# A change to a kernel

A Trainium2 kernel in raw Bass. Each change is traced through the code before it is run; then its result is given, and at the end why.

## The inputs

From the reference program:

~~~python
kernel_name = 'mk_xattn_ffn_d1_seqx_r4_1ac5d1'
~~~

The reference program's inputs, by name, type and shape:

~~~text
x: float32 [8, 256, 512]
ctx_2048: float32 [8, 256, 512]
_lenS2: int32 [8]
L0_xattn_w_q: float32 [512, 512]
L0_xattn_b_q: float32 [512]
L0_xattn_w_k: float32 [512, 512]
L0_xattn_b_k: float32 [512]
L0_xattn_w_v: float32 [512, 512]
L0_xattn_b_v: float32 [512]
L0_xattn_w_k_img: float32 [512, 512]
L0_xattn_b_k_img: float32 [512]
L0_xattn_w_v_img: float32 [512, 512]
L0_xattn_b_v_img: float32 [512]
L0_xattn_w_o: float32 [512, 512]
L0_xattn_b_o: float32 [512]
L0_xattn_g_q: float32 [512]
L0_xattn_g_k: float32 [512]
L0_xattn_g_k_img: float32 [512]
L0_ffn_router_weight: float32 [8, 512]
L0_ffn_router_bias: float32 [8]
L0_ffn_gate_up_proj: float32 [8, 512, 1024]
L0_ffn_gate_up_proj_bias: float32 [8, 1024]
L0_ffn_down_proj: float32 [8, 512, 512]
L0_ffn_down_proj_bias: float32 [8, 512]
~~~

## The kernel

This version passes the check below. Parts that the changes do not touch are left out, as marked.

~~~python
from contextlib import ExitStack
import numpy as np
import concourse.bass as bass
from concourse import mybir
F32 = mybir.dt.float32
F32R = mybir.dt.float32r
BF16 = mybir.dt.bfloat16
U32 = mybir.dt.uint32
I32 = mybir.dt.int32
ALU = mybir.AluOpType
ACT = mybir.ActivationFunctionType
AX = mybir.AxisListType.X
B = 8
S = 256
D = 512
NH = 16
HD = 32
C = 4
NE = 8
T = 2048
LN_EPS = 1e-5
RMS_EPS = 1e-6
SCALE = 1.0 / float(np.sqrt(np.float32(HD)))
ALPHA = 1.702
LIMIT = 7.0
NT = 23
ER = 2048
RW = 520
SKIP = 4096
TR = NE * ER // 128
GW = 2048
DW = 2056
def program(nc, x, ctxT, wqkvo, bias, bd3, rwT, wga, wgb, wd, cst, cm, out):
    qs = [nc.dram_tensor(f"qs{b}", (2, HD, NH * S), F32, kind="Internal").ap() for b in range(B)]
    ks = [nc.dram_tensor(f"ks{b}", (2, HD, NH * S), F32, kind="Internal").ap() for b in range(B)]
    vs = [nc.dram_tensor(f"vs{b}", (128, 2 * D), F32, kind="Internal").ap() for b in range(B)]
    hb = nc.dram_tensor("hb", (T, RW), F32, kind="Internal").ap()
    slot = nc.dram_tensor("slot", ((TR + 1) * 128, 1), F32, kind="Internal").ap()
    with ExitStack() as top:
        queues = {n: [] for n in ("tensor", "vector", "scalar", "gpsimd", "sync")}
        done = {n: top.enter_context(nc.semaphore(f"done_{n}")) for n in ("tensor", "vector", "scalar", "gpsimd")}
        count = {n: 0 for n in done}
        dsem = {}
        dcount = {}
        def op(eng, fn, *waits):
            count[eng] += 1
            queues[eng].append((fn, [w for w in waits if w is not None], done[eng], 1))
            return (done[eng], count[eng])
        def pe(fn, *waits):
            return op("tensor", fn, *waits)
        def dve(fn, *waits):
            return op("vector", fn, *waits)
        def act(fn, *waits):
            return op("scalar", fn, *waits)
        def pool(fn, *waits):
            return op("gpsimd", fn, *waits)
        def dma(eng, key, fn, *waits):
            if key not in dsem:
                dsem[key] = top.enter_context(nc.semaphore(f"d_{key}"))
                dcount[key] = 0
            dcount[key] += 16
            queues[eng].append((fn, [w for w in waits if w is not None], dsem[key], 16))
            return (dsem[key], dcount[key])
        def load(key, dst, src, *waits, eng="sync"):
            return dma(eng, key, lambda e: e.dma_start(dst, src), *waits)
        def sb(ctx, name, shape, dt=F32, side=None):
            return ctx.enter_context(nc.sbuf_tensor(name, shape, dt, side=side))
        bank = [top.enter_context(nc.psum_tensor(f"bank{i}", [128, 512], F32)) for i in range(8)]
# ... lines 69 to 86 left out
        IOTA = cmt[:, 0:32].rearrange("p (t j e) -> p t j e", t=2, j=2)
        IO8 = cmt[:, 0:8]
        EBASE = cmt[:, 32:40]
        RB = cmt[:, 40:56]
        PIDX = cmt[:, 56:57]
        MH = cmt[0:24, 57:58]
        ML = cmt[0:24, 58:59]
        TI8 = cmt[:, 136:136 + 8 * NT].rearrange("p (i e) -> p i e", e=8)
        IT8 = cmt[:, 320:320 + 8 * NT].rearrange("p (i e) -> p i e", e=8)
        TOK = cmt[:, 504:520]
        SPT = cmt[:, 60:61]
        SPR = cmt[:, 61:62]
        skips = sb(top, "skips", [128, TR + 1])
        t_skip = pool(lambda e: e.memset(skips[:], float(SKIP)))
        t_slot = load("slot", slot.rearrange("(p n) o -> p (n o)", p=128), skips[:], t_skip)
        t_run = dve(lambda e: e.tensor_copy(run[:], EBASE), t_cm)
        agenda = {}
        now = [0]
        def after(n, fn):
            agenda.setdefault(now[0] + n, []).append(fn)
        def step_on():
            now[0] += 1
            todo = agenda.setdefault(now[0], [])
            while todo:
                todo.pop(0)()
            del agenda[now[0]]
        def mm3(o, lh, ll, rh, rl):
            def emit(e):
                n = len(lh)
                last = None
                for c in range(n):
                    for j, (a, b) in enumerate(((lh[c], rh[c]), (lh[c], rl[c]), (ll[c], rh[c]))):
                        last = nc.tensor.matmul(o, a, b, start=(c == 0 and j == 0), stop=(c == n - 1 and j == 2))
                return last
            return emit
        def transposes(o, src, n, np_=128, w=128):
            def emit(e):
                for k in range(n):
                    last = nc.tensor.transpose(o[:, k * np_:(k + 1) * np_], src[:, k * w:(k + 1) * w],
                                               ident[0:np_, 0:np_])
                return last
            return emit
        def split_psum(hi, lo, src, ready, *waits):
            th = act(lambda e: e.activation(hi, src, ACT.Copy), ready, *waits)
            tl = dve(lambda e: e.tensor_tensor(lo, src, hi.bitcast(F32), ALU.subtract), th)
            return th, tl
        v_out = [None] * B
        q_out = [None] * B
        k_out = [None] * B
        wo_ctx = ExitStack()
        whi3 = sb(wo_ctx, "wohi", [128, C * D], F32R)
        wlo3 = sb(wo_ctx, "wolo", [128, C * D], F32R)
        bo = sb(wo_ctx, "bo", [128, D])
        bdh = sb(wo_ctx, "bdh", [24, D], F32R)
        bds = sb(wo_ctx, "bds", [24, D], F32R)
        qst = [sb(wo_ctx, "qst0", [128, NH, S], F32R)]
        early = ExitStack()
        wraw = [sb(early, f"wraw{i}", [128, C * D], side="right") for i in range(2)]
        bdr = sb(early, "bdr", [24, D], side="right")
        bdl = sb(early, "bdl", [24, D], side="right")
        mx = [sb(wo_ctx, f"mx{i}", [128, 2, NH]) for i in range(2)]
        st_in = {}
        st_free = [None] * 3
        v_in = {}
        vb = []
        v_free = []
        def load_values(b):
            v_in[b] = load(f"vb{b % 3}", vb[b % 3][:], vs[b], v_out[b], *st_free[b % 3], *v_free)
        def load_stacks(b, pace):
            i = b % 3
            w = list(st_free[i])
            def part(dst, src, tok, quad, plane):
                st_in[b] = load(f"st{i}", dst[i][32 * quad:32 * quad + 32, :, :].bitcast(F32)
                                .rearrange("p h n -> p (h n)"), src[b][plane], tok[b], *w)
            parts = [lambda q=q, p=p: part(qst, qs, q_out, q, p) for q, p in enumerate((0, 0, 1))] + \
                    [lambda q=q, p=p: part(kst, ks, k_out, q, p) for q, p in enumerate((0, 1, 0))]
            if b:
                parts.append(lambda: load_values(b))
            for n, fn in enumerate(parts):
                if pace:
                    after(pace * n + 1, fn)
                else:
                    fn()
        mx_t = {}
        mx_free = [[], []]
        def head(b, cb, h4):
            return h4 * 4 + cb
        def score_max(b, n, k=None):
            cb, h4 = divmod(n, 4)
            s_ = head(b, cb, h4)
            i = b % 3
            if k is None:
                k = (0, 1, 5)[(NH * b + n) % 3]
            def emit(e):
                for t in range(2):
                    last = nc.tensor.matmul(bank[k][:, t * 256:(t + 1) * 256],
                                            qst[i][0:96, s_, t * 128:(t + 1) * 128], kst[i][0:96, s_, :],
                                            start=True, stop=True)
                return last
            g = pe(emit, st_in[b], *free[k])
            def reduce():
                d_ = dve(lambda e: e.tensor_reduce(mx[b % 2][:, :, n], bank[k][:].rearrange("p (t n) -> p t n", t=2),
                                                   AX, ALU.max), g, *mx_free[b % 2])
                free[k] = [d_]
                mx_t[(b, n // 8)] = d_
            free[k] = None
            after(1, reduce)
        with ExitStack() as ctx:
            WH = [sb(ctx, f"wh{i}", [128, C * D], F32R) for i in range(3)] + [whi3]
            WL = [sb(ctx, f"wl{i}", [128, C * D], F32R) for i in range(3)] + [wlo3]
            bi = [sb(ctx, f"bi{i}", [128, D]) for i in range(5)]
            xt = [sb(ctx, f"xt{i}", [128, 2, D]) for i in range(2)]
            st6 = sb(ctx, "st6", [128, 2, 6])
            mv = sb(ctx, "mv", [128, 2, 2])
            ve = sb(ctx, "ve", [128, 2])
            rs = sb(ctx, "rs", [128, 2])
            hn = [sb(ctx, f"hn{i}", [128, D]) for i in range(2)]
            hth = [qst[0][:, 0:4, :], sb(ctx, "hth1", [128, C, S], F32R)]
            htl = [qst[0][:, 4:8, :], sb(ctx, "htl1", [128, C, S], F32R)]
            cr = [sb(ctx, f"cr{i}", [128, C * S]) for i in range(2)]
            cth = [qst[0][:, 8:12, :].rearrange("p c n -> p (c n)"), sb(ctx, "cth1", [128, C * S], F32R)]
            ctl = [qst[0][:, 12:16, :].rearrange("p c n -> p (c n)"), sb(ctx, "ctl1", [128, C * S], F32R)]
            pf = [sb(ctx, f"pf{i}", [128, D]) for i in range(4)]
            sqj = sb(ctx, "sqj", [128, D])
            ss = [sb(ctx, f"ss{i}", [128, 1]) for i in range(4)]
            sr = [sb(ctx, f"sr{i}", [128, 1]) for i in range(4)]
            qth = [sb(ctx, f"qth{i}", [128, C, S], F32R) for i in range(2)]
            qtl = [sb(ctx, f"qtl{i}", [128, C, S], F32R) for i in range(2)]
            vt = [sb(ctx, f"vt{i}", [128, 2 * D]) for i in range(2)]
            x_in = {}
            x_free = [None, None]
            c_in = {}
# ... lines 219 to 222 left out
            def load_batch(b):
                p = b % 2
                x_in[b] = load(f"x{p}", xt[p][:], x[b * S:(b + 1) * S, :].rearrange("(t p) d -> p t d", p=128), x_free[p])
                c_in[b] = load(f"c{p}", cr[p][:], ctxT[b], *c_free[p])
            load_batch(0)
            b_in = None
            w_t = {}
            def load_w(i, p, *waits):
                return load(f"w{p}", wraw[p][:], wqkvo[i], *waits)
            def split_w(i, p, ready):
                th = act(lambda e: e.activation(WH[i][:], wraw[p][:], ACT.Copy), ready)
                tl = dve(lambda e: e.tensor_tensor(WL[i][:], wraw[p][:], WH[i][:].bitcast(F32), ALU.subtract), th)
                w_t[i] = (th, tl)
                return tl
            w0 = load_w(0, 0)
            w1 = load_w(1, 1)
            for i, dst in enumerate(bi):
                b_in = load("bi", dst[:], bias[i])
            b_in = load("bi", bo[:], bias[5])
            t_bd = load("bd", bdr[:], bd3)
            load_batch(1)
# ... lines 244 to 246 left out
            def mbank():
                ring["m"] += 1
                return (ring["m"] - 1) % 4
            def tbank():
                ring["t"] += 1
                return 4 + (ring["t"] - 1) % 4
            def layer_norm(b):
                p = b % 2
                for t in range(2):
                    s_ = dve(lambda e, t=t: e.bn_stats(st6[:, t, :], xt[p][:, t, :]), x_in[b], ln_free[0])
                for t in range(2):
                    a_ = dve(lambda e, t=t: e.bn_aggr(mv[:, t, :], st6[:, t, :]), s_)
                v_ = dve(lambda e: e.tensor_scalar(ve[:], mv[:, :, 1], LN_EPS, None, ALU.add), a_)
                ln_r[0] = pool(lambda e: e.tensor_tensor(rs[:], ve[:], half[:], ALU.pow), v_, t_half)
            def ln_scale(b):
                p = b % 2
                for t in range(2):
                    n_ = dve(lambda e, t=t: e.tensor_scalar(hn[t][:], xt[p][:, t, :], mv[:, t, 0:1], rs[:, t:t + 1],
                                                            ALU.subtract, ALU.mult), ln_r[0], hn_free[t])
                    ln_t[(b, t)] = n_
                ln_free[0] = n_
                x_free[p] = n_
# ... lines 269 to 271 left out
            def ln_transposes(b):
                p = b % 2
                turned = []
                for t in range(2):
                    k = tbank()
                    g = pe(transposes(bank[k], hn[t], 4), ln_t[(b, t)], t_id, *free[k])
                    hn_free[t] = g
                    turned.append((k, g))
                def evacuate():
                    for t, (k, g) in enumerate(turned):
                        src = bank[k][:].rearrange("p (c n) -> p c n", c=4)
                        th, tl = split_psum(hth[p][:, :, t * 128:(t + 1) * 128], htl[p][:, :, t * 128:(t + 1) * 128],
                                            src, g, ht_free[p])
                        free[k] = [th, tl]
                    ht_t[b] = (th, tl)
# ... lines 287 to 289 left out
            def ctx_split(b):
                p = b % 2
                th = act(lambda e: e.activation(cth[p][:], cr[p][:], ACT.Copy), c_in[b], ct_free[p])
                tl = dve(lambda e: e.tensor_tensor(ctl[p][:], cr[p][:], cth[p][:].bitcast(F32), ALU.subtract), th)
                ct_t[b] = (th, tl)
                c_free[p] = [th, tl]
# ... lines 296 to 304 left out
            def bd_split():
                th = act(lambda e: e.activation(bdh[:], bdr[:], ACT.Copy), t_bd)
                tl = dve(lambda e: e.tensor_tensor(bdl[:], bdr[:], bdh[:].bitcast(F32), ALU.subtract), th)
                tm = dve(lambda e: e.tensor_scalar(bdl[:], bdl[:], ML, None, ALU.mult), tl, t_cm)
                return dve(lambda e: e.scalar_tensor_tensor(out=bds[:], in0=bdh[:].bitcast(F32), scalar=MH, in1=bdl[:],
                                                            op0=ALU.mult, op1=ALU.add), tm)
# ... lines 311 to 314 left out
            def project(b, kind, t):
                nonlocal units
                p = b % 2
                k = mbank()
                if kind == 0:
                    lh = [hth[p][:, c, t * 128:(t + 1) * 128] for c in range(C)]
                    ll = [htl[p][:, c, t * 128:(t + 1) * 128] for c in range(C)]
                    ready = ht_t[b]
                else:
                    lh = [cth[p][:, c * S + t * 128:c * S + (t + 1) * 128] for c in range(C)]
                    ll = [ctl[p][:, c * S + t * 128:c * S + (t + 1) * 128] for c in range(C)]
                    ready = ct_t[b]
                rh = [WH[kind][:, c * D:(c + 1) * D] for c in range(C)]
                rl = [WL[kind][:, c * D:(c + 1) * D] for c in range(C)]
                g = pe(mm3(bank[k][:], lh, ll, rh, rl), *ready, *w_t[kind], *free[k])
                if t == 1 and kind == 0:
                    ht_free[p] = g
                if t == 1 and kind == 2:
                    ct_free[p] = g
                if kind == 2:
                    def bias_v():
                        a = dve(lambda e: e.tensor_tensor(vt[p][:, t * D:(t + 1) * D], bank[k][:], bi[2][:], ALU.add),
                                g, b_in, vt_free[p])
                        free[k] = [a]
                        if t == 1:
                            vt_free[p] = v_out[b] = load(f"v{p}", vs[b], vt[p][:], a)
                    after(1, bias_v)
                    return
                u = units % 4
                units += 1
                def bias():
                    a = dve(lambda e: e.tensor_tensor(pf[u][:], bank[k][:], bi[kind][:], ALU.add), g, b_in, pf_free[u])
                    free[k] = [a]
                    s_ = act(lambda e: e.activation(sqj[:], pf[u][:], ACT.Square, accum_out=ss[u][:]), a)
                    def root():
                        m_ = dve(lambda e: e.tensor_scalar(ss[u][:], ss[u][:], 1.0 / D, RMS_EPS, ALU.mult, ALU.add), s_)
                        r_ = pool(lambda e: e.tensor_tensor(sr[u][:], ss[u][:], half[:, 0:1], ALU.pow), m_, t_half)
                        after(1, lambda: normalise(b, kind, t, u, r_))
                    after(1, root)
                after(1, bias)
            def normalise(b, kind, t, u, r_):
                n_ = dve(lambda e: e.scalar_tensor_tensor(out=pf[u][:], in0=pf[u][:], scalar=sr[u][:, 0:1],
                                                          in1=bi[3 + kind][:], op0=ALU.mult, op1=ALU.mult), r_)
                after(1, lambda: to_heads(b, kind, t, u, n_))
            def to_heads(b, kind, t, u, n_):
                k = tbank()
                g = pe(transposes(bank[k], pf[u], 4), n_, *free[k])
                pf_free[u] = g
                src = bank[k][:].rearrange("p (c n) -> p c n", c=4)
                def evacuate():
                    th, tl = split_psum(qth[kind][:, :, t * 128:(t + 1) * 128], qtl[kind][:, :, t * 128:(t + 1) * 128],
                                        src, g, qt_free[kind])
                    free[k] = [th, tl]
                    if t == 1:
                        store_heads(b, kind, th, tl)
                after(1, evacuate)
            def store_heads(b, kind, th, tl):
                dst = (qs if kind == 0 else ks)[b]
                for n, (tile, tok) in enumerate(((qth[kind], th), (qtl[kind], tl))):
                    for h4 in range(4):
                        o = dst[n].rearrange("d (h m) -> d h m", h=4)[:, h4, :]
                        i = tile[32 * h4:32 * h4 + 32, :, :].bitcast(F32).rearrange("p c n -> p (c n)")
                        z = load(f"s{kind}", o, i, tok)
                qt_free[kind] = z
                (q_out if kind == 0 else k_out)[b] = z
            one_t = []
            for b in range(B):
                for n, (kind, t) in enumerate(((0, 0), (1, 0), (2, 0), (0, 1), (1, 1), (2, 1))):
                    step_on()
                    if b == B - 1 and n == 0:
                        st_free[0] = [ht_free[0], ct_free[0], *w_t[2], *w_t[3], t_bds]
                        load_stacks(0, 0)
                        one_t.append(dve(lambda e: e.memset(kst[0][96:97, :, :].bitcast(F32), 1.0), *st_free[0]))
                    project(b, kind, t)
                    if b == B - 1 and n >= 3:
                        score_max(0, n - 3, tbank())
                    if b + 1 < B:
                        if n == 0 and b > 0:
                            load_batch(b + 1)
                        elif n == 1:
                            layer_norm(b + 1)
                        elif n == 2:
                            ln_scale(b + 1)
                            ctx_split(b + 1)
                        elif n == 3:
                            after(1, ln_transposes(b + 1))
                    if b == 0 and n == 4:
                        split_w(3, 1, w3)
                        t_bds = bd_split()
                        early.close()
                        kst = [sb(wo_ctx, "kst0", [128, NH, S], F32R, side="right")]
            for n in range(6):
                step_on()
                score_max(0, n + 3, tbank())
            step_on()
            over_a = [(done[n], count[n]) for n in ("tensor", "vector", "scalar", "gpsimd")] + \
                     [(dsem[k], dcount[k]) for k in ("s0", "s1", "v0", "v1")]
        with ExitStack() as ctx:
            qst += [sb(ctx, f"qst{i}", [128, NH, S], F32R) for i in (1, 2)]
            kst += [sb(ctx, f"kst{i}", [128, NH, S], F32R) for i in (1, 2)]
            vb += [sb(ctx, f"vb{i}", [128, 2 * D]) for i in range(3)]
            nm = [sb(ctx, f"nm{i}", [8, 2, 128]) for i in range(2)]
            pt = [sb(ctx, f"pt{i}", [128, 512]) for i in range(6)]
            rec = [sb(ctx, f"rec{i}", [128, S]) for i in range(1)]
            of = [sb(ctx, f"of{i}", [128, S]) for i in range(2)]
            oh_ = [sb(ctx, f"oh{i}", [128, C, S], F32R) for i in range(2)]
            ol_ = [sb(ctx, f"ol{i}", [128, C, S], F32R) for i in range(2)]
            xb = [sb(ctx, f"xb{i}", [128, D]) for i in range(4)]
            hr = [sb(ctx, f"hr{i}", [128, RW]) for i in range(2)]
            h2t = [sb(ctx, f"h2t{i}", [128, 512]) for i in range(2)]
            st6B = sb(ctx, "st6b", [128, 6])
            mvB = [sb(ctx, f"mvb{i}", [128, 2]) for i in range(2)]
            veB = [sb(ctx, f"veb{i}", [128, 1]) for i in range(2)]
            rsB = [sb(ctx, f"rsb{i}", [128, 1]) for i in range(2)]
            nmB = [sb(ctx, f"nmb{i}", [128, 1]) for i in range(2)]
            nm_free = [None, None]
            lg = sb(ctx, "lg", [128, 2, NE])
            m8 = sb(ctx, "m8", [128, 2, 8])
            ix = sb(ctx, "ix", [128, 2, 8], U32)
            ixf = sb(ctx, "ixf", [128, 2, 8])
            oht = sb(ctx, "oht", [128, 2, 2, NE])
            dd = sb(ctx, "dd", [128, 2])
            ee = sb(ctx, "ee", [128, 2])
            se = sb(ctx, "se", [128, 2])
            wa = sb(ctx, "wa", [128, 2])
            wb = sb(ctx, "wb", [128, 2])
            tmp8 = sb(ctx, "tmp8", [128, 2, NE])
            M = sb(ctx, "M", [128, 2, NE], BF16)
            pos = sb(ctx, "pos", [128, 2, NE])
            pr = sb(ctx, "pr", [128, 2, 2, NE])
            sl = sb(ctx, "sl", [128, 4])
            si = [sb(ctx, f"si{i}", [128, 4], U32) for i in range(2)]
            sc3 = sb(ctx, "sc3", [128, 2, 3, NE])
            s3t = sb(ctx, "s3t", [24, 256], F32R)
            ob = [sb(ctx, f"ob{i}", [128, D]) for i in range(2)]
            m_in = {}
            v_free += over_a
            st_free[1] = st_free[2] = over_a
            for i in range(1, 3):
                one_t.append(dve(lambda e, i=i: e.memset(kst[i][96:97, :, :].bitcast(F32), 1.0), *over_a))
            def send_max(b, half_):
                k = 6
                def emit(e):
                    for t in range(2):
                        last = nc.tensor.transpose(bank[k][0:8, t * 128:(t + 1) * 128],
                                                   mx[b % 2][:, t, 8 * half_:8 * half_ + 8], ident[:])
                    return last
                g = pe(emit, mx_t[(b, half_)], *free[k])
                if half_:
                    mx_free[b % 2] = [g]
                a_ = act(lambda e: e.activation(nm[half_][:].rearrange("h t n -> h (t n)"), bank[k][0:8, 0:256],
                                                ACT.Copy, scale=-1.0), g, m_in.get((b - 1, half_)), *(over_a if b == 0 else ()))
                free[k] = [a_]
                row = qst[b % 3][96:97, :, :].bitcast(F32).rearrange("p (h c) n -> p c h n", c=4)
                for j in range(2):
                    m_in[(b, half_)] = load(f"m{half_}", row[:, 2 * half_ + j, :, :],
                                            nm[half_][4 * j:4 * j + 4, :, :].rearrange("h t n -> h (t n)"), a_)
            pt_free = [None] * 6
            pt_t = {}
            pn = [0]
            def probs(b, n):
                cb, h4 = divmod(n, 4)
                s_ = head(b, cb, h4)
                i = b % 3
                k = 2 + n % 2
                u = pn[0] % 6
                pn[0] += 1
                def emit(e):
                    for t in range(2):
                        last = nc.tensor.matmul(bank[k][:, t * 256:(t + 1) * 256],
                                                kst[i][0:97, s_, t * 128:(t + 1) * 128], qst[i][0:97, s_, :],
                                                start=True, stop=True)
                    return last
                g = pe(emit, st_in[b], m_in[(b, n // 8)], one_t[b % 3], *free[k])
                a_ = act(lambda e: e.activation(pt[u][:], bank[k][:], ACT.Exp, scale=SCALE), g, pt_free[u])
                free[k] = [a_]
                pt_t[(b, n)] = (u, a_)
                return g
            o_t = {}
            of_free = [None, None]
            o_free = [None, None]
            gn = [0]
            def values(b, g4):
                k = 4
                f = gn[0] % 2
                gn[0] += 1
                us = [pt_t[(b, 4 * g4 + j)] for j in range(4)]
                def emit(e):
                    for half_ in range(2):
                        for t in range(2):
                            for j in range(4):
                                lhs = onef[:] if half_ else vb[b % 3][:, t * D + g4 * 128 + 32 * j:t * D + g4 * 128 + 32 * j + 32]
                                last = nc.tensor.matmul(bank[k][32 * j:32 * j + 32, half_ * 256:half_ * 256 + 256], lhs,
                                                        pt[us[j][0]][:, t * 256:(t + 1) * 256],
                                                        start=(t == 0), stop=(t == 1))
                    return last
                g = pe(emit, *[u[1] for u in us], v_in[b], t_onef, *free[k])
                for u in us:
                    pt_free[u[0]] = g
                free[k] = None
                rs_ = []
                def invert(a):
                    rs_.append(dve(lambda e: e.reciprocal(rec[0][:, a:a + 128], bank[k][:, 256 + a:384 + a]), g))
                def divide():
                    m_ = dve(lambda e: e.tensor_tensor(of[f][:], bank[k][:, 0:256], rec[0][:], ALU.mult), rs_[1], of_free[f])
                    free[k] = [m_]
                    h_ = act(lambda e: e.activation(oh_[b % 2][:, g4, :], of[f][:], ACT.Copy), m_, o_free[b % 2])
                    l_ = pool(lambda e: e.tensor_tensor(ol_[b % 2][:, g4, :], of[f][:], oh_[b % 2][:, g4, :].bitcast(F32),
                                                        ALU.subtract), h_, o_free[b % 2])
                    of_free[f] = l_
                    o_t[b] = (h_, l_)
                after(1, lambda: invert(0))
                after(2, lambda: invert(128))
                after(3, divide)
                return g
            xb_free = [None] * 4
            xb_in = {}
            hr_free = [None, None]
            x2_t = {}
            h2_t = {}
            ob_free = [None, None]
            base_out = []
            lg_t = {}
            def load_x(b):
                for t in range(2):
                    u = 2 * (b % 2) + t
                    z = load(f"xb{u}", xb[u][:], x[b * S + t * 128:b * S + (t + 1) * 128, :], xb_free[u],
                             *(over_a if b < 2 else ()))
                    def add_bo(t=t, u=u, z=z):
                        xb_in[(b, t)] = pool(lambda e: e.tensor_tensor(xb[u][:], xb[u][:], bo[:], ALU.add), z, b_in)
                    if b < 2:
                        add_bo()
                    else:
                        after(6, add_bo)
            def out_project(b, t):
                k = 6 + t
                lh = [oh_[b % 2][:, c, t * 128:(t + 1) * 128] for c in range(C)]
                ll = [ol_[b % 2][:, c, t * 128:(t + 1) * 128] for c in range(C)]
                rh = [whi3[:, c * D:(c + 1) * D] for c in range(C)]
                rl = [wlo3[:, c * D:(c + 1) * D] for c in range(C)]
                g = pe(mm3(bank[k][:], lh, ll, rh, rl), *o_t[b], *w_t[3], *free[k])
                if t == 1:
                    o_free[b % 2] = g
                free[k] = None
                u = 2 * (b % 2) + t
                def residual():
                    a_ = dve(lambda e: e.tensor_tensor(xb[u][:], bank[k][:], xb[u][:], ALU.add), g, xb_in[(b, t)])
                    free[k] = [a_]
                    s_ = dve(lambda e: e.bn_stats(st6B[:], xb[u][:]), a_)
                    s_ = dve(lambda e: e.bn_aggr(mvB[t][:], st6B[:]), s_, nm_free[t])
                    v_ = dve(lambda e: e.tensor_scalar(veB[t][:], mvB[t][:, 1:2], LN_EPS, None, ALU.add), s_)
                    r_ = pool(lambda e: e.tensor_tensor(rsB[t][:], veB[t][:], half[:, 0:1], ALU.pow), v_, nm_free[t])
                    def scale():
                        n_ = dve(lambda e: e.tensor_scalar(nmB[t][:], mvB[t][:, 0:1], rsB[t][:, 0:1], -1.0,
                                                           ALU.mult, ALU.mult), r_, nm_free[t])
                        h_ = act(lambda e: e.activation(hr[t][:, 0:512], xb[u][:], ACT.Identity, scale=rsB[t][:, 0:1],
                                                        bias=nmB[t][:, 0:1]), n_, hr_free[t])
                        nm_free[t] = h_
                        h2_t[(b, t)] = h_
                    after(2, scale)
                after(1, residual)
            h2t_free = [None, None]
            def router_turn(b, t):
                k = 7
                g = pe(transposes(bank[k], hr[t], 4), h2_t[(b, t)], *free[k])
                a_ = act(lambda e: e.activation(h2t[t][:], bank[k][:], ACT.Copy), g, h2t_free[t])
                free[k] = [a_]
                h2t_t[t] = a_
            h2t_t = [None, None]
            def router(b, t):
                k = 6
                def emit(e):
                    for c in range(C):
                        last = nc.tensor.matmul(bank[k][:, t * 8:t * 8 + 8], h2t[t][:, c * 128:(c + 1) * 128],
                                                rw[:, c * NE:(c + 1) * NE], start=(c == 0), stop=(c == C - 1))
                    return last
                g = pe(emit, h2t_t[t], t_rw, *free[k])
                h2t_free[t] = g
                free[k] = [g]
                lg_t[(b, t)] = g
            rk = [None]
            si_free = [None, None]
            def choose(b):
                k2 = 6
                c_ = dve(lambda e: e.tensor_tensor(lg[:].rearrange("p t e -> p (t e)"), bank[k2][:, 0:16], RB, ALU.add),
# ... lines 600 to 610 left out
                M_ = dve(lambda e: e.tensor_tensor(M[:], oht[:, :, 0, :], oht[:, :, 1, :], ALU.add), o_, rk[0])
# ... lines 612 to 630 left out
            def rank(b, M_):
                k = 7
                def emit(e):
                    r = bank[k]
                    nc.tensor.matmul(r[:, 0:8], tri[:], M[:, 0, :], start=True, stop=True)
                    nc.tensor.matmul(r[:, 8:16], tri[:], M[:, 1, :], start=True, stop=False)
                    nc.tensor.matmul(r[:, 8:16], ones[:], M[:, 0, :], start=False, stop=True)
                    nc.tensor.matmul(r[:, 16:24], ones[:], M[:, 0, :], start=True, stop=False)
                    return nc.tensor.matmul(r[:, 16:24], ones[:], M[:, 1, :], start=False, stop=True)
                g = pe(emit, M_, t_tri, t_ones, *free[k])
                rk[0] = g
                free[k] = None
                return g
            def place(b, g, y_):
                k = 7
                p_ = dve(lambda e: e.tensor_tensor(pos[:], bank[k][:, 0:16].rearrange("p (t e) -> p t e", t=2),
                                                   run[:].unsqueeze(1).to_broadcast([128, 2, NE]), ALU.add), g, t_run, run_t[0])
                n_ = dve(lambda e: e.tensor_tensor(run[:], bank[k][:, 16:24], run[:], ALU.add), p_)
                run_t[0] = n_
                free[k] = [n_]
                q_ = dve(lambda e: e.tensor_tensor(pr[:], oht[:], pos[:].unsqueeze(2).to_broadcast([128, 2, 2, NE]), ALU.mult), p_)
                r_ = dve(lambda e: e.tensor_reduce(sl[:], pr[:].rearrange("p t j e -> p (t j) e"), AX, ALU.add), q_)
                i_ = dve(lambda e: e.tensor_copy(si[b % 2][:], sl[:]), r_, si_free[b % 2])
                for t in range(2):
                    for j in range(2):
                        n = 2 * t + j
                        z = dma("gpsimd", f"sc{b % 2}", lambda e, n=n, t=t: e.indirect_dma_start(
                            slot, bass.IndirectOffsetOnAxis(ap=si[b % 2][:, n:n + 1], axis=0),
                            TOK[:, 2 * b + t:2 * b + t + 1], None), i_, t_slot)
                    hr_free[t] = load(f"hr{t}", hb[b * S + t * 128:b * S + (t + 1) * 128, :], hr[t][:], y_)
                si_free[b % 2] = z
            run_t = [None]
            def turn_scores(b, z2):
                k = 6
                def emit(e):
                    for t in range(2):
                        last = nc.tensor.transpose(bank[k][0:24, t * 128:(t + 1) * 128],
                                                   sc3[:, t, :, :].rearrange("p a e -> p (a e)"), ident[:])
                    return last
                g = pe(emit, z2, *free[k])
                s3_free[0] = g
                a_ = act(lambda e: e.activation(s3t[:], bank[k][0:24, 0:256], ACT.Copy), g, s3t_free[0])
                free[k] = [a_]
                return a_
            def add_bias(b, a_):
                gs = []
                for t in range(2):
                    k = 7 - t
                    g = pe(lambda e, t=t, k=k: nc.tensor.matmul(bank[k][:], s3t[:, t * 128:(t + 1) * 128], bds[:],
                                                                start=True, stop=True), a_, t_bds, *free[k])
                    free[k] = None
                    gs.append(g)
                s3t_free[0] = g
                def store():
                    for t in range(2):
                        k = 7 - t
                        d_ = dve(lambda e, t=t, k=k: e.tensor_tensor(ob[t][:], bank[k][:], xb[2 * (b % 2) + t][:], ALU.add), gs[t], ob_free[t])
                        free[k] = [d_]
                        xb_free[2 * (b % 2) + t] = d_
                        ob_free[t] = load(f"ob{t}", out[b * S + t * 128:b * S + (t + 1) * 128, :], ob[t][:], d_)
                    base_out.append(ob_free[0])
                    base_out.append(ob_free[1])
                    if b + 2 < B:
                        load_x(b + 2)
                after(1, store)
            load_values(0)
            load_stacks(1, 1)
            after(8, lambda: load_x(0))
            after(9, lambda: load_stacks(2, 2))
            after(16, lambda: load_x(1))
            def route(b):
                keep = {}
                def first():
                    keep["M"], keep["e"], keep["o"] = choose(b)
                def second():
                    keep["g"] = rank(b, keep["M"])
                    keep["y"], keep["z"] = weigh(b, keep["e"], keep["o"])
                def third():
                    place(b, keep["g"], keep["y"])
                    keep["a"] = turn_scores(b, keep["z"])
                for n, fn in ((0, lambda: out_project(b, 0)), (1, lambda: out_project(b, 1)),
                              (4, lambda: router_turn(b, 0)), (5, lambda: router_turn(b, 1)),
                              (6, lambda: router(b, 0)), (7, lambda: router(b, 1)), (8, first), (10, second),
                              (12, third), (14, lambda: add_bias(b, keep["a"]))):
                    after(n, fn)
            for step in range(-1, B + 2):
                bB, bC, bD = step + 1, step, step - 1
                for n in range(9 if step < 0 else 0, NH):
                    if bD == B - 1 and n == 6:
                        after(1, lambda: route(B - 1))
                    if bD < B - 1 and n == 7 and bD >= 0:
                        after(1, lambda bD=bD: route(bD))
                    step_on()
                    if bB < B:
                        score_max(bB, n)
                        if n == 10:
                            send_max(bB, 0)
                    if 0 <= bC < B:
                        probs(bC, n)
                        if n == 2:
                            send_max(bC, 1)
                    if 0 <= bD < B and n == 1:
                        gv = values(bD, 3)
                        if bD + 3 < B:
                            st_free[bD % 3] = [gv]
                            load_stacks(bD + 3, 2)
                    if 0 <= bC < B and n >= 5 and n % 4 == 1:
                        values(bC, n // 4 - 1)
            assert not agenda
            over_b = [(done[n], count[n]) for n in ("tensor", "vector", "scalar", "gpsimd")] + base_out[-2:] + \
                     [(dsem[k], dcount[k]) for k in ("sc0", "sc1", "hr0", "hr1")]
        wo_ctx.close()
        with ExitStack() as ctx:
            raw = [sb(ctx, f"raw{i}", [128, DW]) for i in range(3)]
            wh = [sb(ctx, f"eh{i}", [128, 3, GW], F32R) for i in range(2)]
            wl = [sb(ctx, f"el{i}", [128, 3, GW], F32R) for i in range(2)]
            gb = [sb(ctx, f"gb{i}", [128, 8]) for i in range(2)]
            xs = [sb(ctx, f"xs{i}", [128, 2, RW]) for i in range(2)]
            xh = [sb(ctx, f"xh{i}", [128, C, S], F32R) for i in range(2)]
            xl = [sb(ctx, f"xl{i}", [128, C, S], F32R) for i in range(2)]
            ga = [sb(ctx, f"ga{i}", [128, S]) for i in range(3)]
            up = [sb(ctx, f"up{i}", [128, S]) for i in range(3)]
# ... lines 753 to 778 left out
            def bc(ap, n):
                return ap.unsqueeze(2).to_broadcast([128, NT, n])
            def ch(fn, *w):
                last[0] = dve(fn, last[0], *w)
                return last[0]
# ... lines 784 to 802 left out
            t_gi = ch(lambda e: e.tensor_copy(gi[:], gk[:, 2:3]))
            t_tab = dma("gpsimd", "tab", lambda e: e.indirect_dma_start(
                tab[:], None, slot.rearrange("(a n) o -> a (n o)", n=128),
                bass.IndirectOffsetOnAxis(ap=gi[0:2 * NT, :], axis=0)), t_gi, *over_b)
# ... lines 807 to 811 left out
            t_wx = ch(lambda e: e.tensor_copy(wx[:], ba[:]))
            g_ids = pe(lambda e: nc.tensor.transpose(bank[0][:, 0:2 * NT], tab[:], ident[0:2 * NT, 0:2 * NT]), t_tab, *free[0])
            ch(lambda e: e.tensor_copy(ids[:], bank[0][:, 0:2 * NT]), g_ids)
            free[0] = [last[0]]
# ... lines 816 to 825 left out
            def gather(key, dst, src, idx, *w):
                return dma("gpsimd", key, lambda e: e.indirect_dma_start(
                    dst, None, src, bass.IndirectOffsetOnAxis(ap=idx, axis=0)), *w)
            def fetch_x(i):
                for r in range(2):
                    z = gather(f"xs{i % 2}", xs[i % 2][:, r, :], hb, gx[:, 2 * i + r:2 * i + r + 1], t_gx, *xs_free[i % 2],
                               *(over_b if i < 2 else ()))
                xs_in[i] = z
            def fetch_w(i, part):
                src = (wga, wgb, wd)[part]
                n = DW if part == 1 else GW
                z = gather(f"raw{part}", raw[part][:, 0:n], src, wx[:, i:i + 1], t_wx, *(raw_free[part] or ()),
                           *(over_b if i == 0 else ()))
                w_in[(i, part)] = z
            w_in = {}
            def split_high(i, part):
                p = i % 2
                th = act(lambda e: e.activation(wh[p][:, part, :], raw[part][:, 0:GW], ACT.Copy), w_in[(i, part)],
                         wh_free[p][part])
                w_hi[(i, part)] = th
            def split_low(i, part):
                p = i % 2
                th = w_hi[(i, part)]
                if part == 1:
                    tb = dve(lambda e: e.tensor_copy(gb[p][:], raw[1][:, GW:DW]), w_in[(i, 1)], *(gb_free[p] or ()))
                tl = dve(lambda e: e.tensor_tensor(wl[p][:, part, :], raw[part][:, 0:GW], wh[p][:, part, :].bitcast(F32),
                                                   ALU.subtract), th)
                raw_free[part] = [th, tl]
                w_ok[(i, part)] = [th, tl] + ([tb] if part == 1 else [])
                if i + 1 < NT:
                    fetch_w(i + 1, part)
# ... lines 857 to 880 left out
            def gate_up(i, m):
# ... lines 882 to 885 left out
                def emit(e):
                    for h in range(2):
                        o = bank[k][:, h * 256:(h + 1) * 256]
                        for c in range(C):
                            off = (c % 2) * 1024 + h * 512 + m * 128
                            lh = wh[p][:, c // 2, off:off + 128]
                            ll = wl[p][:, c // 2, off:off + 128]
                            nc.tensor.matmul(o, lh, xh[p][:, c, :], start=(c == 0), stop=False)
                            nc.tensor.matmul(o, lh, xl[p][:, c, :], start=False, stop=False)
                            last_ = nc.tensor.matmul(o, ll, xh[p][:, c, :], start=False, stop=(c == C - 1))
                    return last_
                g = pe(emit, *x_ok[i], *w_ok[(i, 0)], *w_ok[(i, 1)], *free[k])
# ... lines 898 to 924 left out
            def activate_low(n):
                i, m = divmod(n, C)
                if not 0 <= i < NT:
                    return
                p = i % 2
                q = n % 3
                h_ = stage[n]
                l_ = dve(lambda e: e.tensor_tensor(al[p][:, m, :], sg[q][:], ah[p][:, m, :].bitcast(F32), ALU.subtract), h_)
                sg_free[q] = l_
                a_ok[i] = (h_, l_)
# ... lines 935 to 951 left out
            def add_rows(i, toks):
                p = i % 2
                prev = add_t[0]
                for r in range(2):
                    z = dma("gpsimd", f"add{p}", lambda e, r=r: e.indirect_dma_start(
                        out, bass.IndirectOffsetOnAxis(ap=ti[:, 2 * i + r:2 * i + r + 1], axis=0), ys[r][:], None,
                        bounds_check=T - 1, oob_is_err=False, compute_op=ALU.add), toks[r], t_ti, *(prev or base_out))
                for r in range(2):
                    ys_free[r] = z
                add_t[0] = [z]
# ... lines 962 to 969 left out
            for i in range(NT + 1):
                for m in range(C):
# ... lines 972 to 989 left out
                    if m == 3 and i > 0:
                        add_rows(i - 1, [y0, down(i - 1, 1)])
            queues["sync"].append((None, [add_t[0][0]] + base_out[-2:], None, 0))
        block = top.enter_context(nc.Block())
        def drive(name):
            def body(e):
                seen = {}
                for fn, waits, sem, n in queues[name]:
                    for s, v in waits:
                        if seen.get(id(s), 0) < v:
                            e.wait_ge(s, v)
                            seen[id(s)] = v
                    if fn is not None:
                        fn(e).then_inc(sem, n)
            return body
        block.tensor(drive("tensor"))
        block.vector(drive("vector"))
        block.scalar(drive("scalar"))
        block.gpsimd(drive("gpsimd"))
        block.sync(drive("sync"))
def constants():
# ... lines 1011 to 1015 left out
    cm[:, 0:32] = np.tile(np.arange(8), 4)
# ... lines 1017 to 1024 left out
    cm[:, 320:320 + 8 * NT] = np.tile(np.arange(8), NT)
    cm[:, 504:520] = p[:, None] + 128 * np.arange(16)[None, :]
    return cst, cm
def kernel(**inputs):
# ... lines 1029 to 1035 left out
    cm[:, 40:56] = np.tile(g[f + "router_bias"], 2)[None, :]
# ... lines 1037 to 1056 left out
    args = [nc.dram_tensor(k, v.shape, _mybir.dt.from_np(v.dtype), kind="ExternalInput").ap() for k, v in arrays.items()]
    args.append(nc.dram_tensor("out_0", (T, D), _mybir.dt.float32, kind="ExternalOutput").ap())
# ... lines 1059 to 1062 left out
~~~

## The check

Each version is built for the chip and then run in the instruction-level simulator with its race detector on. The run must end, and the outputs must be finite and agree with the reference within bounds. A version can fail by a data race, a semaphore race, a deadlock, NaN or inf, wrong values, a read of memory that it has not written, or a refusal by the build. The simulator fills memory that was never written with NaN and refuses most reads of bytes that still belong to an earlier tile. The race detector takes semaphore waits and drains, with what follows from them, as order. Queue order serves between TensorE's matmuls and transposes, except in the row-tile case below; on another engine it does not order a compute instruction's write after an earlier compute instruction's read, whatever the distance. It also counts as data races, when nothing orders them, two engines on one PSUM bank and 32-partition quadrant, reads included; two matmuls from different row tiles of one tiling mode into one bank and quadrant; and two Pool instructions in which different Q7 cores both read or both write the same 16 partitions, the cores being counted from each operand's start partition. A wait on an engine's compute instruction covers its earlier compute instructions. Most reads of SBUF or PSUM bytes last written under another tensor's name are refused, padding included.

## Change 1, to the kernel above

~~~diff
--- before.py
+++ after.py
@@ -160,7 +160,7 @@
                                 .rearrange("p h n -> p (h n)"), src[b][plane], tok[b], *w)
             parts = [lambda q=q, p=p: part(qst, qs, q_out, q, p) for q, p in enumerate((0, 0, 1))] + \
                     [lambda q=q, p=p: part(kst, ks, k_out, q, p) for q, p in enumerate((0, 1, 0))]
-            if b:
+            if b > 1:
                 parts.append(lambda: load_values(b))
             for n, fn in enumerate(parts):
                 if pace:
@@ -377,14 +377,12 @@
                         z = load(f"s{kind}", o, i, tok)
                 qt_free[kind] = z
                 (q_out if kind == 0 else k_out)[b] = z
-            one_t = []
             for b in range(B):
                 for n, (kind, t) in enumerate(((0, 0), (1, 0), (2, 0), (0, 1), (1, 1), (2, 1))):
                     step_on()
                     if b == B - 1 and n == 0:
                         st_free[0] = [ht_free[0], ct_free[0], *w_t[2], *w_t[3], t_bds]
                         load_stacks(0, 0)
-                        one_t.append(dve(lambda e: e.memset(kst[0][96:97, :, :].bitcast(F32), 1.0), *st_free[0]))
                     project(b, kind, t)
                     if b == B - 1 and n >= 3:
                         score_max(0, n - 3, tbank())
@@ -403,15 +401,11 @@
                         t_bds = bd_split()
                         early.close()
                         kst = [sb(wo_ctx, "kst0", [128, NH, S], F32R, side="right")]
-            for n in range(6):
-                step_on()
-                score_max(0, n + 3, tbank())
-            step_on()
-            over_a = [(done[n], count[n]) for n in ("tensor", "vector", "scalar", "gpsimd")] + \
-                     [(dsem[k], dcount[k]) for k in ("s0", "s1", "v0", "v1")]
+            projected = (done["tensor"], count["tensor"])
         with ExitStack() as ctx:
-            qst += [sb(ctx, f"qst{i}", [128, NH, S], F32R) for i in (1, 2)]
-            kst += [sb(ctx, f"kst{i}", [128, NH, S], F32R) for i in (1, 2)]
+            for i in (1, 2):
+                qst.append(sb(ctx, f"qst{i}", [128, NH, S], F32R))
+                kst.append(sb(ctx, f"kst{i}", [128, NH, S], F32R))
             vb += [sb(ctx, f"vb{i}", [128, 2 * D]) for i in range(3)]
             nm = [sb(ctx, f"nm{i}", [8, 2, 128]) for i in range(2)]
             pt = [sb(ctx, f"pt{i}", [128, 512]) for i in range(6)]
@@ -447,11 +441,21 @@
             sc3 = sb(ctx, "sc3", [128, 2, 3, NE])
             s3t = sb(ctx, "s3t", [24, 256], F32R)
             ob = [sb(ctx, f"ob{i}", [128, D]) for i in range(2)]
+            st_free[1] = [projected]
+            load_stacks(1, 1)
+            for n in range(6):
+                step_on()
+                score_max(0, n + 3, tbank())
+            step_on()
+            over_a = [(done[n], count[n]) for n in ("tensor", "vector", "scalar", "gpsimd")] + \
+                     [(dsem[k], dcount[k]) for k in ("s0", "s1", "v0", "v1")]
             m_in = {}
             v_free += over_a
-            st_free[1] = st_free[2] = over_a
-            for i in range(1, 3):
-                one_t.append(dve(lambda e, i=i: e.memset(kst[i][96:97, :, :].bitcast(F32), 1.0), *over_a))
+            st_free[2] = over_a
+            one_t = []
+            for i, w in enumerate((st_free[0], st_free[1], over_a)):
+                one_t.append(pool(lambda e, i=i: e.memset(kst[i][96:97, :, :].bitcast(F32), 1.0), *w,
+                                  (done["gpsimd"], count["gpsimd"])))
             def send_max(b, half_):
                 k = 6
                 def emit(e):
@@ -694,7 +698,7 @@
                         load_x(b + 2)
                 after(1, store)
             load_values(0)
-            load_stacks(1, 1)
+            load_values(1)
             after(8, lambda: load_x(0))
             after(9, lambda: load_stacks(2, 2))
             after(16, lambda: load_x(1))
~~~

### Trace

1. Hunks in order.
- Hunk 1: `load_stacks` appends `load_values(b)` only for b > 1. Touches `vb`, `v_in`, keys `vb{b%3}`.
- Hunk 2: `one_t = []` and the DVE memset of `kst[0][96:97]` leave phase A.
- Hunk 3: the six tail steps with `score_max(0, n + 3, tbank())` and `over_a` leave phase A. New token `projected` is the TensorE count at the end of the b loop. Allocation order becomes qst1, kst1, qst2, kst2.
- Hunk 4: `st_free[1] = [projected]`, `load_stacks(1, 1)`, the six steps and `over_a` now run after the phase B allocations. The three row-96 memsets move to Pool with waits `st_free[0]`, `st_free[1]`, `over_a`, plus the previous Pool count.
- Hunk 5: `load_stacks(1, 1)` is replaced by `load_values(1)`.

2. What is still pending when the b loop ends? The agenda for b = 7, with steps s0..s5 for n = 0..5:
- (0,1) is projected at s3: bias s4, root s5, normalise s6, `to_heads` s7, evacuate and `store_heads` s8.
- (1,1) is projected at s4: bias s5, root s6, normalise s7, `to_heads` s8, store s9.
- (2,1) is projected at s5: `bias_v` at s6.
- (1,0) is projected at s1: `to_heads` s5, evacuate s6.
The seven later `step_on()` calls are s6..s12, so all of these run before `over_a` is formed. The closures hold the phase A tensors `pf`, `qth`, `qtl`, `vt`, `bi`, `ss`, `sr`, whose context has now closed. Every instruction is emitted later in `drive`, after the phase contexts close, so the handles are used the same way as before; the names in the closures (`pf`, `qth`, `bi`) are not rebound by phase B. What matters is which bytes phase B writes early.

3. Where do qst1 and kst1 land? Phase A allocates, after `mx`, WH0..2 and WL0..2, each 2048 × 4 = 8192 B per partition: offsets 0 to 49152 from the start of the scope. Then `bi0` starts at 49152. `qst1` and `kst1` are [128, 16, 256] fp32, 16384 B each. With allocation in declaration order from the same base, qst1 covers WH0 and WH1 (0 to 16384), kst1 covers WH2 and WL0 (16384 to 32768). qst2 covers WL1 and WL2, kst2 covers bi0..bi4 and part of xt. In the new order both slot-1 tensors lie over weight tiles only.

4. Who last touches WH0, WH1, WH2, WL0? The writers are `split_w` on ACT and DVE; the readers are the `mm3` matmuls in `project`, which wait on `*w_t[kind]`. The last reader is `project(7, 2, 1)` at s5, reading WH2 and WL2. `projected` is taken after s5, with `score_max(0, 2)` as the last TensorE entry, and a wait on an engine's compute instruction covers its earlier compute instructions. DVE's read of `WH[i]` in `split_w` is covered through `w_t[kind]`, which each matmul waited on. The DMA writes into qst1 and kst1 carry `*w` = `[projected]`, so write after read is ordered.

5. The paced loads. `load_stacks(1, 1)` schedules parts n = 0..5 with `after(n + 1, fn)`: s6..s11. No seventh part exists since b > 1 is false. `w = list(st_free[1])` is read at the call, after the assignment. Sources `qs[1]`, `ks[1]` wait on `q_out[1]`, `k_out[1]`, set long before. Key `st1` reaches 6 × 16 = 96; `st_in[1]` is (st1, 96). Its first use is `score_max(1, 0)` in step 0 of the phase B loop, after s11. Only the full count 96 is waited on until slot 1 is reloaded for b = 4, which waits on `gv`. Formerly the value load shared no key with these, so the counts are as before.

6. Could the sync queue block? At s6 the sync engine waits for `projected`. TensorE work up to s5 needs `st_in[0]` (loads queued at s0) and earlier loads, all ahead in the sync queue. Stores `v1` (s6) and `s0`, `s1` (s8, s9) queue behind it, and nothing before `projected` needs them. No cycle forms. `over_a` still reads the final `dcount` of s0, s1, v0, v1, since it is formed after s12.

7. Banks in the tail. `score_max(0, n + 3, tbank())` and `to_heads` call `tbank()` in the same sequence as before. At each step the new part stands in the agenda behind or ahead of the other items but touches no bank and no `free[k]`. The last reduce runs at s12, so `free[k]` is restored.

8. The memsets on Pool. Each writes partition 96 only, in SBUF, fp32 view, 16 × 256 elements, starting at a quadrant boundary; GpSimd memset on SBUF is a listed operation in the Trainium skill's GPSIMD Engine Reference. All three have a single operand starting at partition 96 with one partition, so one core writes each. Each waits on `(done["gpsimd"], count["gpsimd"])`, evaluated before `op` increments, so it waits for the previous Pool instruction; the Q7 rule is closed by that chain.
- i = 0: kst0 aliases the `early` tensors `wraw`; `st_free[0]` holds `w_t[2]` and `w_t[3]`, the readers of `wraw`. `score_max` reads `kst[0][0:96]`, not row 96.
- i = 1: waits on `projected`; the DMAs write partitions 0..95, disjoint from 96.
- i = 2: waits on `over_a`, which covers `bi` and `xt` users.
`probs` waits on `one_t[b % 3]` before reading `kst[i][0:97]`; indices 0, 1, 2 match slots.

9. Waits lost with the DVE memsets. The old kst1 and kst2 memsets made the DVE queue wait on `over_a`, and that ordered every later DVE write into phase B tiles (`rec`, `of`, `st6B`, `lg`, `ob`) after phase A. Now DVE has no direct wait. Is it recovered? The first DVE instructions in phase B are `score_max` reduces into `mx`, a `wo_ctx` tensor, not aliased. The first aliased DVE write is `invert` in `values(0, 0)` at step 0, n = 5, waiting on `g`. That matmul group waits on `v_in[0]`, and `load_values(0)` waits on `*v_free`, which contains `over_a`. So DVE is ordered after phase A from there on. ACT's first aliased write, `nm` in `send_max(0, 0)`, carries `over_a` itself, and `pt` follows it on the same queue after that wait. Pool waits on `over_a` in memset 2 before `add_bo`. `mx[1]` is first written with `mx_free[1]` empty, as before.

10. `load_values(1)`. It waits on `v_out[1]`, `st_free[1]` and `v_free` (`over_a`). `vb` and `v_free` are filled by then. `v_in[1]` is set before `values(1, 0)`. `send_max(1, 0)` writes `qst[1][96:97]` after an ACT copy that follows the `over_a` wait, and row 96 is written under qst1 before `probs` reads it. For b = 2, `load_stacks(2, 2)` uses `st_free[2] = over_a`, and b ≥ 3 still appends the value load.

11. Weighing. Space totals are unchanged. No deadlock, semaphore or value fault was found. The riskiest new access is the early DMA into `qst[1]` and `kst[1]` while phase A's tail still runs. It is closed by `st_free[1] = [projected]`, given that those 32768 bytes lie over WH0..WH2 and WL0, which the allocation order indicates. The lost DVE wait is recovered through `v_in[0]`. The forecast is a pass.

Verdict before the run: it passes the check (chance of passing: 80 in 100).

### Result

The version failed with a data race.

~~~text
RaceCondition: Serialization hazard (Pool instruction with Q7 core 0 writing SBUF partitions 96-111 then Pool instruction with Q7 core 6 writing SBUF partitions 96-111): the earlier instruction is Pool instruction #49 and engine Pool is only synchronized with Pool instructions through #48 when the current instruction issues; two Q7 cores both reading, or both writing, the same 16 SBUF partitions at the same time can corrupt data and hang the Pool engine (seen on trn2 hardware). Make the Pool engine wait for the earlier instruction's completion before it issues the current one.
Earlier instruction:
I-10222 :  PL Memset wait:S[done_gpsimd]>=43 out=[dt.float32@kst2_set+393216:[[4096, 1], [1, 4096]]] mode=Const constant=1065353216  update:S[done_gpsimd]++1
Current instruction:
I-10225 :  PL TensorTensor wait:S[d_bi]>=96 out=[dt.float32@xb0_set:[[512, 128], [1, 512]]] in=[dt.float32@xb0_set:[[512, 128], [1, 512]], dt.float32@bo_set:[[512, 128], [1, 512]]] op=AluOpType.add  update:S[done_gpsimd]++1
~~~

## Trying a fix

The earlier line's Memset writes partition 96 of `kst2`. Cores are counted from the operand's start partition, so Q7 core 0 writes in 96-111. The current line's TensorTensor is the first `add_bo`: `xb0` starts at partition 0, so core 6 writes 96-111. Hunk 4 moved the memsets to Pool and ordered each after its predecessor, but nothing orders the next Pool instruction after the last one, #49. `add_bo` waits on `z` and `b_in` only; the load behind `z` waits on `over_a`, formed before the memsets, and the Memset's own wait for 43 reaches only #48. `load_x(0)` runs at step 0, n = 0, before the Pool subtraction of `values(0, 0)`. `add_bo` must wait on `one_t[2]`; placed there, the wait covers all later Pool instructions, and the memsets stay on Pool.

~~~diff
--- before.py
+++ after.py
@@ -546,5 +546,5 @@
                              *(over_a if b < 2 else ()))
                     def add_bo(t=t, u=u, z=z):
-                        xb_in[(b, t)] = pool(lambda e: e.tensor_tensor(xb[u][:], xb[u][:], bo[:], ALU.add), z, b_in)
+                        xb_in[(b, t)] = pool(lambda e: e.tensor_tensor(xb[u][:], xb[u][:], bo[:], ALU.add), z, b_in, one_t[2])
                     if b < 2:
                         add_bo()
~~~

The first `add_bo` now waits for the count that the `kst2` memset raises, so core 0 has finished before core 6 writes; later calls find that count in `seen` and add no wait. The memset is ahead in the Pool queue and needs only `over_a` and its predecessor, so no cycle forms. Counts and space stay the same. What remains is a second fault in the early slot-1 loads or the dropped DVE waits, which the trace's order appears to cover. Chance of passing: 88 in 100.

The patched version passed the check.

The run confirms that the wait on `one_t[2]` closes the hazard, and no second fault appeared in the simulator; the patched version was not run on a chip. The patch cures the fault and keeps the memsets on Pool, giving up only overlap between the third memset and the first `add_bo`. "`add_bo` must wait on `one_t[2]`" is too strong: a wait-only entry in the `gpsimd` queue before it would also serve.

## Why change 1 failed

The deciding rule comes from the check: two different Q7 cores must not both read or both write the same 16 partitions unordered, whatever the tensors, and each core is counted from its operand's start partition. In the kernel before the change, the row-96 memsets ran on VectorE and the printed Pool compute operands start at partition 0, so in those instructions each block of 16 partitions always met the same core. The hazard is real on trn2.

The trace in hindsight. Step 8 went wrong at "the Q7 rule is closed by that chain". It looked only backwards from each memset, and it stopped at "one core writes each" without naming the core.

Step 9 had the very pair in hand, "Pool waits on `over_a` in memset 2 before `add_bo`", but tested only the order against phase A. In the printed lines `one_t` was waited on only by TensorE in `probs`. Step 11 therefore ranked the early DMA into `qst[1]` and `kst[1]` as the main risk, though the patched version keeps it and passes.

Step 6 misplaced one store. `bias_v` entered the agenda for s6 before `load_stacks(1, 1)` was called, so the `v1` store queues ahead of the first paced load. Its finding of no cycle stands, since that store needs no TensorE work past `projected`.

To carry over. When an instruction is moved to Pool, count its Q7 cores from each operand's start partition, and check for a Pool completion wait on both sides: against the last Pool instruction before it and the first one after it in which a different core reads, or writes, the same 16 partitions as it does, even in another tensor.
